# A change to a kernel

A Trainium2 kernel in Tile. Each change is traced through the code before it is run; then its result is given, and at the end why.

## The inputs

From the reference program:

~~~python
kernel_name = 'mk_prb_d1_jaxref_r2_1632b0'
~~~

The reference program's inputs, by name, type and shape:

~~~text
L0_attn_x: float32 [8, 1024, 512]
L0_attn_wq: float32 [512, 16, 32]
L0_attn_wk: float32 [512, 16, 32]
L0_attn_wv: float32 [512, 16, 32]
L0_attn_wo: float32 [512, 512]
L0_attn_omega: float32 [128, 32]
L0_attn_ln1_g: float32 [512]
L0_attn_ln1_b: float32 [512]
L0_attn_w1: float32 [512, 2048]
L0_attn_b1: float32 [2048]
L0_attn_w2: float32 [2048, 512]
L0_attn_b2: float32 [512]
L0_attn_ln2_g: float32 [512]
L0_attn_ln2_b: float32 [512]
L0_ffn_W_r: float32 [512, 512]
L0_ffn_W_k: float32 [512, 512]
L0_ffn_W_v: float32 [512, 512]
L0_ffn_mu_r: float32 [512]
L0_ffn_mu_k: float32 [512]
~~~

## The kernel

This version passes the check below.

~~~python
import heapq
import math
from contextlib import ExitStack
from itertools import islice
import concourse.bass as bass
import concourse.tile as tile
from concourse import mybir
from concourse._compat import with_exitstack
F32 = mybir.dt.float32
F16 = mybir.dt.float16
I32 = mybir.dt.int32
AF = mybir.ActivationFunctionType
ALU = mybir.AluOpType
AX = mybir.AxisListType
PSUM = bass.MemoryType.PSUM
DRAM = bass.MemoryType.DRAM
NB, S, D = 8, 1024, 512
H, HK, M = 16, 32, 128
FF = 2048
NG = 4
BLK = 512
XO = 16
NBK = NB * S // BLK
SX = 4.0
SW = 256.0
SV = 4.0
SU = 16.0
SG = 16.0
SKA = 4.0
KSC = 32.0 ** -0.25
EPSP = 0.375
LNA = math.log(EPSP / (1e-6 * 128.0 ** 0.5))
ZSUM = 2.0 ** 8
BF16 = mybir.dt.bfloat16
QLO = ['p', 'v', 'p', 'v']
BF16 = mybir.dt.bfloat16
NU = NB * 8
KPOOL = {"v", "skk", "e2", "ekh", "ekl", "kvp0", "kvp1", "kvp2", "kvp3", "kvb0", "kvb1", "kvb2", "kvb3",
         "xt", "nbL", "mvL", "mxk", "bik", "nsqk", "kvr", "kvz", "eps"}
CPOOL = {"xb", "mx4", "xs", "df", "xm", "kr", "rsg"}
QPOOL = {"xq", "skq", "eq", "pq", "nm", "rc", "ot", "oT", "mxq", "biq", "nsqq", "zq", "epq", "w1s"}
U2_BUFS = 6
WPOOL = {"v": 4, "q": 1}
LASTF = 10
CM0 = 7
TK = 72.55
TQ = 72.6
TC = 78.8
TM = 81.6
QT = (0.68, 0.77, 0.86, 0.95)
QDT = (0.27, 0.49)
QDF = (0.45, 0.75)
QF = (0.10, 0.30, 0.52, 0.90)
@with_exitstack
def block_kernel(ctx, tc, x, wq, wk, wv, wo, om3, ln1_g, ln1_b, w1, b1, w2, b2,
                 ln2_g, ln2_b, wr, wkk, wvv, mu_r, mu_k, out):
    nc = tc.nc
    dram = ctx.enter_context(tc.tile_pool(name="dram", bufs=1, space=DRAM))
    xn_d = [dram.tile([128, D], F32, name=f"xnd{i}") for i in range(NB * 8)]
    xt_d = [dram.tile([128, 2, 4, BLK], F16, name=f"xtd{i}") for i in range(NBK)]
    w1_d = [dram.tile([128, 2, 4, 128], F16, name=f"w1d{i}") for i in range(16)]
    w2_d = [dram.tile([128, 2, 512], F16, name=f"w2d{i}") for i in range(16)]
    z_d = [dram.tile([128, NG, 2, 4, 33], F16, name=f"zd{i}") for i in range(NB)]
    ep_d = [dram.tile([128, NG, 4, 33], F32, name=f"epd{i}") for i in range(NB)]
    ff_d = [dram.tile([128, D], F32, name=f"ffd{i}") for i in range(NB * 8)]
    pmm = ctx.enter_context(tc.tile_pool(name="pmm", bufs=2, space=PSUM))
    mem = {"n": 0}
    def mmt(shape, name):
        mem["n"] += 1
        if "px" in mem and mem["n"] % 3 == 0:
            return mem["px"].tile(shape, F32, name=name, tag="mm")
        return pmm.tile(shape, F32, name=name, tag="mm")
    wp = ctx.enter_context(tc.tile_pool(name="wA", bufs=1))
    sp = ctx.enter_context(tc.tile_pool(name="spA", bufs=2))
    low = ExitStack()
    early = ExitStack()
    proj = ExitStack()
    last = ExitStack()
    qctx = ExitStack()
    mctx = ExitStack()
    pools = {}
    P = {}
    pin = {"pe": None}
    def open_k():
        pools["wk"] = early.enter_context(tc.tile_pool(name="wK", bufs=1, side="right"))
        pools["k"] = early.enter_context(tc.tile_pool(name="spK", bufs=2, side="right"))
    def open_c():
        pools["wc"] = low.enter_context(tc.tile_pool(name="wC", bufs=1))
        pools["c"] = low.enter_context(tc.tile_pool(name="spC", bufs=2))
    def open_q():
        early.close()
        pools["wq"] = qctx.enter_context(tc.tile_pool(name="wQ", bufs=1, side="right"))
        pools["q"] = qctx.enter_context(tc.tile_pool(name="spQ", bufs=2, side="right"))
    def open_m():
        low.close()
        pools["wm"] = mctx.enter_context(tc.tile_pool(name="wM", bufs=1))
        pools["m"] = mctx.enter_context(tc.tile_pool(name="spM", bufs=2))
    def open_p():
        mem["px"] = proj.enter_context(tc.tile_pool(name="pmx", bufs=1, space=PSUM))
        pac = proj.enter_context(tc.tile_pool(name="pac", bufs=1, space=PSUM))
        ppj = proj.enter_context(tc.tile_pool(name="ppj", bufs=2, space=PSUM, side="right"))
        P["pj"] = (ppj, "pj", [128, 2, 4, 128])
        P["ac"] = (pac, "ac", [128, 512])
        mem["ac"] = pst("kac", "ac")
    def after(ins, name):
        tc.add_manual_dep(
            ins, name, mybir.DependencyInfo(mybir.DependencyClass.NoSync, mybir.DependencyReason.DATA),
            reason="issue order",
        )
    def chained(key, r):
        if key in pin:
            if pin[key]:
                after(r.ins, pin[key])
            pin[key] = r.ins.name
        return r
    def mm(*a, **k):
        return chained("pe", nc.tensor.matmul(*a, **k))
    def mm3(ps, stat, mov, sel_s, sel_m):
        n = 0
        for c in range(4):
            for a, w in ((0, 0), (0, 1), (1, 0)):
                mm(ps, sel_s(stat[a], c), sel_m(mov[w], c), start=(n == 0), stop=(n == 11))
                n += 1
    def tail_banks():
        pin["ex"] = None
        proj.close()
        del mem["px"]
        pS = last.enter_context(tc.tile_pool(name="pS", bufs=2, space=PSUM, reuse_waits="tile"))
        P["pj"] = (pS, "pS", [128, 1, 4, 128])
        P["ac"] = (pS, "pS", [128, 512])
        mem["acc"] = mctx.enter_context(
            tc.tile_pool(name="pacc", bufs=4, space=PSUM, side="right", reuse_waits="tile")
        )
    def end_banks():
        last.close()
        mem["pw"] = mctx.enter_context(tc.tile_pool(name="pw", bufs=2, space=PSUM, reuse_waits="tile"))
    def st(shape, dt, name, bufs=2, tag=None):
        tag = tag or name
        pool = pools["k"] if tag in KPOOL else pools["c"] if tag in CPOOL else pools["q"] if tag in QPOOL else sp
        return pool.tile(shape, dt, name=name, tag=tag, bufs=bufs)
    def sm_(shape, dt, name, bufs=2, tag=None):
        return pools["m"].tile(shape, dt, name=name, tag=tag or name, bufs=bufs)
    def pst(name, k):
        pool, tag, shape = P[k]
        return pool.tile(shape, F32, name=name, tag=tag)
    def pac_t(name, n, pat=None, at=None, **kw):
        t = pst(name, "ac")[:, 0:n] if at is None else mem["ac"][:, at:at + n]
        return t.rearrange(pat, **kw) if pat else t
    class Pinned:
        def __init__(self, eng, key):
            self.eng, self.key = eng, key
            pin[key] = None
        def __getattr__(self, nm):
            f = getattr(self.eng, nm)
            return lambda *a, **k: chained(self.key, f(*a, **k))
    dve, act, gps, spq = (
        Pinned(nc.vector, "dve"), Pinned(nc.scalar, "act"), Pinned(nc.gpsimd, "gps"), Pinned(nc.sync, "spq")
    )
    def us(t):
        return t / 15.4
    def stats(pool, t, mv, tag, bufs=2):
        bst = pool.tile([128, 6], F32, name="bst" + tag, tag="bst" + tag, bufs=bufs)
        dve.bn_stats(bst, t)
        dve.bn_aggr(mv, bst)
    def rsqrt(pool, mv, eps, tag, scale=1.0, bufs=2):
        n = mv.shape[1]
        def sm(nm):
            return pool.tile([128, n], F32, name=nm + tag, tag=nm + tag, bufs=bufs)
        v = sm("va")
        dve.tensor_scalar(v, mv[:, :, 1], eps, None, ALU.add)
        y = sm("rs")
        yi = y.bitcast(I32)
        dve.tensor_scalar(yi, v.bitcast(I32), 1, None, ALU.logical_shift_right)
        dve.tensor_scalar(yi, yi, -1, 0x5F3759DF, ALU.mult, ALU.add)
        w = sm("nw")
        dve.tensor_tensor(w, v, y, ALU.mult)
        dve.tensor_tensor(w, w, y, ALU.mult)
        dve.scalar_tensor_tensor(w, w, -10.0 / 3.0, w, ALU.add, ALU.mult)
        dve.scalar_tensor_tensor(y, w, 5.0, y, ALU.add, ALU.mult)
        kap = -3.0 * scale / 16.0
        dve.scalar_tensor_tensor(w, v, kap * 9.0 / 64.0, y, ALU.mult, ALU.mult)
        dve.tensor_tensor(w, w, y, ALU.mult)
        dve.scalar_tensor_tensor(y, w, -3.0 * kap, y, ALU.add, ALU.mult)
        return y
    def ln_stats(pool, ts, eps, tag, scale=1.0, bufs=2):
        n = len(ts)
        mv = pool.tile([128, n, 2], F32, name="mv" + tag, tag="mv" + tag, bufs=bufs)
        for i, t in enumerate(ts):
            stats(pool, t, mv[:, i, :], tag, bufs)
        y = rsqrt(pool, mv, eps, tag, scale, bufs)
        return [(mv[:, i, 0:1], y[:, i:i + 1]) for i in range(n)]
    ones16 = wp.tile([128, 128], F16)
    gps.memset(ones16, 1.0)
    zmean = wp.tile([128, 128], BF16)
    gps.memset(zmean, 1.0 / ZSUM)
    epsc = wp.tile([128, 1], F32)
    gps.memset(epsc, EPSP)
    oms = wp.tile([96, 128], F16)
    mur = wp.tile([128, 4], F32)
    muk = wp.tile([128, 4], F32)
    def consts():
        o3 = sp.tile([96, 128], F32, tag="e", bufs=4, name="o3")
        spq.dma_start(out=o3, in_=om3)
        omf = sp.tile([96, 128], F16, tag="e", bufs=4, name="omf")
        act.activation(omf, o3, AF.Copy, scale=SU)
        oml = sp.tile([96, 128], F16, tag="e", bufs=4, name="oml")
        dve.scalar_tensor_tensor(oml, o3, SU, omf, ALU.mult, ALU.subtract)
        dve.tensor_copy(oms[0:64, :], omf[0:64, :])
        dve.tensor_copy(oms[64:96, :], oml[64:96, :])
        spq.dma_start(out=mur, in_=mu_r)
        spq.dma_start(out=muk, in_=mu_k)
    W = {}
    WSRC = {"v": wv, "k": wk, "q": wq, "fk": wkk, "fr": wr, "fv": wvv, "o": wo}
    def load_w(nm):
        pool = pools["wk"] if nm in "vk" else wp if nm == "q" else pools["wq"] if nm == "o" else pools["wc"]
        wh = pool.tile([128, 4, 512], F16, name="wh" + nm)
        wl = pool.tile([128, 4, 512], F16, name="wl" + nm)
        W[nm] = (wh, wl)
        n = 4 if nm == "v" else 2
        for c0 in range(0, 4, n):
            sts = []
            for c in range(c0, c0 + n):
                t = sp.tile([128, 512], F32, name="wst", tag="e", bufs=4)
                spq.dma_start(out=t, in_=WSRC[nm][c * 128:(c + 1) * 128, :])
                sts.append(t)
            yield 0.35
            for c, t in zip(range(c0, c0 + n), sts):
                act.activation(wh[:, c, :], t, AF.Copy, scale=SW)
                if nm in WPOOL and c < WPOOL[nm]:
                    act.activation(t, t, AF.Copy, scale=SW)
                    gps.tensor_tensor(wl[:, c, :], t, wh[:, c, :], ALU.subtract)
                else:
                    dve.scalar_tensor_tensor(wl[:, c, :], t, SW, wh[:, c, :], ALU.mult, ALU.subtract)
                yield 0.1
    xblk = {}
    xbt = {}
    xst = {}
    xts = {}
    xmv = {}
    vt = {}
    stk = {}
    kst = {}
    nrm = {}
    qst = {}
    kvp = {}
    kvz = {}
    ots = {}
    zq = {}
    xq = {}
    def Lx(i):
        xt = xts[i] = st([128, D], F32, "xt", 6)
        spq.dma_start(out=xt, in_=x[i * 128:(i + 1) * 128, :])
    def Ls(i):
        n, k = divmod(i, 4)
        if k == 0:
            xmv[n] = st([128, 4, 2], F32, "mvL", 2)
        stats(pools["k"], xts[i], xmv[n][:, k, :], "L")
    def Lr(n):
        mv = xmv[n]
        y = rsqrt(pools["k"], mv, 1e-5, "L", SX)
        nb = st([128, 4], F32, "nbL", 2)
        dve.scalar_tensor_tensor(nb, mv[:, :, 0], -1.0, y, ALU.mult, ALU.mult)
        xst[n] = (nb, y)
    def Ln(b, j):
        blk = j // 4
        i = b * 8 + j
        if j % 4 == 0:
            xb = st([128, 2, 4, XO + BLK], F16, "xb", 3)
            if blk == 0:
                gps.memset(xb[:, :, :, XO - 1:XO], 0.0)
            else:
                gps.tensor_copy(
                    xb[:, :, :, XO - 1:XO], xbt[b, blk - 1][:, :, :, XO + BLK - 1:XO + BLK]
                )
            xbt[b, blk] = xb
            xblk[b, blk] = (xb[:, 0], xb[:, 1])
        xb = xbt[b, blk]
        tt = slice((j % 4) * 128 + XO, (j % 4) * 128 + XO + 128)
        xt = xts.pop(i)
        nb, rs = xst[i // 4]
        act.activation(xt, xt, AF.Identity, bias=nb[:, i % 4:i % 4 + 1], scale=rs[:, i % 4:i % 4 + 1])
        yield us(0.65)
        hl = st([128, 2, D], F16, "u2", U2_BUFS)
        act.copy(hl[:, 0, :], xt)
        yield us(0.75)
        gps.tensor_tensor(hl[:, 1, :], xt, hl[:, 0, :], ALU.subtract)
        yield us(2.6)
        spq.dma_start(
            out=xb[:, :, :, tt], in_=hl.rearrange("p z (c k) -> p (z c) k", c=4), transpose=True
        )
        spq.dma_start(out=xn_d[i], in_=xt)
    def xstore(b, blk):
        spq.dma_start(out=xt_d[b * 2 + blk], in_=xbt[b, blk][:, :, :, XO:XO + BLK])
    def V(b, j):
        xp = xblk[b, j // 4]
        tt = slice((j % 4) * 128 + XO, (j % 4) * 128 + XO + 128)
        ps = mmt([128, 512], "psv")
        mm3(ps, xp, W["v"], lambda t, c: t[:, c, tt], lambda t, c: t[:, c, :])
        p3 = ps.rearrange("p (h k) -> p h k", h=H)
        sc = SV / (SX * SW)
        yield us(2.7)
        v = st([128, H, 65], F16, "v", 7)
        vt[b, j] = v
        gps.memset(v[:, :, 32:33], 1.0)
        act.activation(v[:, :, 0:32], p3, AF.Copy, scale=sc)
        yield us(1.5)
        dve.scalar_tensor_tensor(v[:, :, 33:65], p3, sc, v[:, :, 0:32], ALU.mult, ALU.subtract)
    def proj_a(kind, b, u):
        blk, g = divmod(u, NG)
        ps = mmt([128, 512], "psu")
        gs = slice(g * 128, (g + 1) * 128)
        if kind == "k":
            mov, tsl = xblk[b, blk], slice(XO, XO + BLK)
        else:
            if g == 0:
                xq[b, blk] = st([128, 2, 4, BLK], F16, "xq", 1)
                spq.dma_start(out=xq[b, blk], in_=xt_d[b * 2 + blk])
            t = xq[b, blk]
            mov, tsl = (t[:, 0], t[:, 1]), slice(0, BLK)
        mm3(ps, W[kind], mov, lambda t, c: t[:, c, gs], lambda t, c: t[:, c, tsl])
        sc = KSC * SU / (SX * SW)
        if kind == "k":
            yield us(2.65)
        u2 = st([128, 2, BLK], F16, "u2", U2_BUFS)
        act.activation(u2[:, 0, :], ps, AF.Copy, scale=sc)
        if kind == "k":
            yield us(1.2)
        dve.scalar_tensor_tensor(u2[:, 1, :], ps, sc, u2[:, 0, :], ALU.mult, ALU.subtract)
        if kind == "k":
            yield us(1.2)
        ud = dram.tile([128, 2, BLK], F16, name="ud", tag="ud" + kind, bufs=8)
        spq.dma_start(out=ud, in_=u2)
        stk[kind, b, u] = ud
        uT = st([128, 2, 4, 128], F16, "u2", U2_BUFS)
        spq.dma_start(out=uT, in_=u2.rearrange("p z (t k) -> p (z t) k", t=4), transpose=True)
        nrm[kind, b, u] = uT
    def norm(kind, b, u):
        uT = nrm[kind, b, u]
        uu = st([128, 4, 4, 32], F32, "e", 4)
        gps.tensor_tensor(uu.rearrange("p t h k -> p t (h k)"), uT[:, 0], uT[:, 1], ALU.add)
        uu = uu.rearrange("p t h k -> p (t h) k")
        if kind == "k":
            yield us(4.0)
        act.activation(uu, uu, AF.Square, scale=1.0 / SU)
        if kind == "k":
            yield us(6.0)
        sq = st([128, 16], F32, "sq")
        dve.tensor_reduce(sq, uu, AX.X, ALU.add)
        nsq = st([128, 16], F32, "nsq" + kind, 3)
        dve.tensor_scalar(nsq, sq, -0.5, LNA, ALU.mult, ALU.add)
        nrm[kind, b, u] = nsq
    def proj_l(kind, b, u):
        ud = stk[kind, b, u]
        sk = st([96, 4, BLK], F16, "sk" + kind, 2)
        for r, z in ((0, 0), (32, 1), (64, 0)):
            spq.dma_start(
                out=sk[r:r + 32, :, :], in_=ud[:, z, :].rearrange("(j k) t -> k j t", j=4)
            )
        stk[kind, b, u] = sk
    def exps(kind, b, u, t0, nt, e):
        sk, nsq = stk[kind, b, u], nrm[kind, b, u]
        pj = pst("pj", "pj")
        for w in range(nt):
            for h in range(4):
                mm(
                    pj[:, w, h, :], sk[:, h, (t0 + w) * 128:(t0 + w + 1) * 128], oms, start=True, stop=True
                )
        n = nt * 4
        mx = st([128, n], F32, "mx" + kind, 4)
        dve.tensor_reduce(mx, pj[:, 0:nt].rearrange("p w h m -> p (w h) m"), AX.X, ALU.max)
        bi = st([128, n], F32, "bi" + kind, 4)
        dve.scalar_tensor_tensor(
            bi, mx, -1.0 / (SU * SU), nsq[:, t0 * 4:t0 * 4 + n], ALU.mult, ALU.add
        )
        for w in range(nt):
            for h in range(4):
                chained("ex", act.activation(
                    e[:, w, h, :], pj[:, w, h, :], AF.Exp, bias=bi[:, w * 4 + h:w * 4 + h + 1],
                    scale=1.0 / (SU * SU),
                ))
    def KB(b, u, p):
        sk, nsq = stk["k", b, u], nrm["k", b, u]
        e = st([128, 2, 4, 128], F32, "e2", 2)
        pj = pst("pj", "pj")
        for w in range(2):
            for h in range(4):
                mm(
                    pj[:, w, h, :], sk[:, h, (p * 2 + w) * 128:(p * 2 + w + 1) * 128], oms, start=True, stop=True
                )
        yield us(1.0)
        mx = st([128, 8], F32, "mxk", 4)
        dve.tensor_reduce(mx, pj.rearrange("p w h m -> p (w h) m"), AX.X, ALU.max)
        yield us(1.3)
        bi = st([128, 8], F32, "bik", 4)
        dve.scalar_tensor_tensor(bi, mx, -1.0 / (SU * SU), nsq[:, p * 8:p * 8 + 8], ALU.mult, ALU.add)
        yield us(1.5 if p == 0 else 4.4)
        for w in range(2):
            for h in range(4):
                act.activation(
                    e[:, w, h, :], pj[:, w, h, :], AF.Exp, bias=bi[:, w * 4 + h:w * 4 + h + 1],
                    scale=1.0 / (SU * SU),
                )
            yield us(1.45)
        eh = st([128, 2, 4, 128], F16, "ekh", 3)
        el = st([128, 2, 4, 128], F16, "ekl", 3)
        act.activation(eh, e, AF.Identity, bias=epsc)
        yield us(5.5)
        dve.scalar_tensor_tensor(el, e, EPSP, eh, ALU.add, ALU.subtract)
        kst[b, u, p] = (eh, el)
    def KC(b, u):
        blk, g = divmod(u, NG)
        ac = pac_t("ackv", 260, "p (h k) -> p h k", at=0, h=4)
        for t in range(4):
            eh, el = kst[b, u, t // 2]
            v = vt[b, blk * 4 + t]
            for h in range(4):
                hh = g * 4 + h
                mm(
                    ac[:, h, :], eh[:, t % 2, h, :], v[:, hh, :], start=(t == 0 and h == 0), stop=False,
                    skip_group_check=True,
                )
                mm(
                    ac[:, h, 0:33], el[:, t % 2, h, :], v[:, hh, 0:33], start=False,
                    stop=(t == 3 and h == 3), skip_group_check=True,
                )
        yield us(2.5)
        if blk == 0:
            kp = st([128, 4, 65], F32, f"kvp{g}", 1)
            dve.tensor_copy(kp, ac)
            kvp[b, g] = kp
        else:
            kt = kvp[b, g]
            dve.tensor_tensor(kt, kt, ac, ALU.add)
        if blk:
            zb = st([128, 4], BF16, f"kvb{g}", 1)
            dve.tensor_copy(zb, kt[:, :, 32:33].rearrange("p h o -> p (h o)"))
            yield us(0.9)
            gps.tensor_tensor(kt[:, :, 0:32], kt[:, :, 0:32], kt[:, :, 33:65], ALU.add)
            kvz[b, g] = (kt, zb)
    def KD(b, g):
        kt, zb = kvz[b, g]
        sm = pac_t("acs", 4, at=500)
        mm(sm, zmean, zb, start=True, stop=True)
        yield us(8.6)
        rz = st([128, 4], F32, "kvr", 2)
        dve.reciprocal(rz, sm)
        kn = kt[:, :, 0:33]
        dve.tensor_tensor(kn, kn, rz[:, :, None].to_broadcast([128, 4, 33]), ALU.mult)
        z = st([128, 2, 4, 33], F16, "kvz", 2)
        dve.tensor_copy(z[:, 0], kn)
        dve.tensor_tensor(z[:, 1], kn, z[:, 0], ALU.subtract)
        kvz[b, g] = z
    def KE(b, g):
        z = kvz[b, g]
        sm = pac_t("acs", 132, "p (h k) -> p h k", at=320, h=4)
        mm(sm, ones16, z[:, 0], start=True, stop=False)
        mm(sm, ones16, z[:, 1], start=False, stop=True)
        yield us(1.3)
        ep = st([128, 4, 33], F32, "eps", 2)
        act.activation(ep, sm, AF.Copy, scale=EPSP)
        yield us(2.5)
        spq.dma_start(out=z_d[b][:, g], in_=z)
        spq.dma_start(out=ep_d[b][:, g], in_=ep)
    mixd = {}
    kact = {}
    rr = {}
    def mix(bk, p):
        b, blk = divmod(bk, 2)
        hh, ll = xblk[b, blk]
        if p == 0:
            mixd[bk] = {nm: st([128, 2, 4, BLK], F16, "mx4", 4) for nm in "kr"}
        xm = {nm: st([128, 2, BLK], F32, "xm", 2) for nm in "kr"}
        o = XO - 1
        for w in range(2):
            c = p * 2 + w
            xs = st([128, BLK + 1], F32, "xs", 1)
            gps.tensor_tensor(xs, hh[:, c, o:o + BLK + 1], ll[:, c, o:o + BLK + 1], ALU.add)
            yield us(1.5)
            df = st([128, BLK], F32, "df", 1)
            gps.tensor_tensor(df, xs[:, 1:BLK + 1], xs[:, 0:BLK], ALU.subtract)
            yield us(4.0)
            for nm, mu in (("k", muk), ("r", mur)):
                dve.scalar_tensor_tensor(
                    xm[nm][:, w], df, mu[:, c:c + 1], xs[:, 0:BLK], ALU.mult, ALU.add
                )
                yield us(1.2)
        yield us(1.2)
        cs = slice(p * 2, p * 2 + 2)
        for nm in "kr":
            m = mixd[bk][nm]
            act.copy(m[:, 0, cs, :], xm[nm])
            yield us(3.2)
            dve.tensor_tensor(m[:, 1, cs, :], xm[nm], m[:, 0, cs, :], ALU.subtract)
            yield us(0.4)
    def ffn_k(bk, d):
        if d == 0:
            kact[bk] = st([128, 2, 4, BLK], F16, "kx4", 4, "mx4")
        k4 = kact[bk]
        m = mixd[bk]["k"]
        ps = mmt([128, BLK], "psk")
        ds = slice(d * 128, (d + 1) * 128)
        mm3(ps, W["fk"], (m[:, 0], m[:, 1]), lambda t, c: t[:, c, ds], lambda t, c: t[:, c, :])
        yield us(3.2)
        kr = st([128, BLK], F32, "kr", 2)
        act.activation(kr, ps, AF.Relu, scale=SKA ** 0.5 / (SX * SW))
        yield us(0.8)
        act.activation(kr, kr, AF.Square)
        yield us(0.8)
        act.copy(k4[:, 0, d, :], kr)
        yield us(0.8)
        gps.tensor_tensor(k4[:, 1, d, :], kr, k4[:, 0, d, :], ALU.subtract)
    def ffn_r(bk, t):
        m = mixd[bk]["r"]
        ps = mmt([128, 512], "psr")
        tt = slice(t * 128, (t + 1) * 128)
        mm3(ps, (m[:, 0], m[:, 1]), W["fr"], lambda a, c: a[:, c, tt], lambda a, c: a[:, c, :])
        yield us(3.2)
        r = st([128, 512], F32, "rsg", 2)
        act.activation(r, ps, AF.Tanh, scale=0.5 / (SX * SW))
        rr[bk, t] = r
    def ffn_o(bk, t):
        k4 = kact[bk]
        ps = mmt([128, 512], "psf")
        tt = slice(t * 128, (t + 1) * 128)
        mm3(ps, (k4[:, 0], k4[:, 1]), W["fv"], lambda a, c: a[:, c, tt], lambda a, c: a[:, c, :])
        yield us(3.2)
        r = rr[bk, t]
        dve.scalar_tensor_tensor(r, r, 1.0, ps, ALU.add, ALU.mult)
        yield us(4.2)
        spq.dma_start(out=ff_d[bk * 4 + t], in_=r)
    def QB(b, u, t):
        if t == 0:
            qst[b, u] = []
        if u == 0 and t == 0:
            z = st([128, NG, 2, 4, 33], F16, "zq", 2)
            spq.dma_start(out=z, in_=z_d[b])
            ep = st([128, NG, 4, 33], F32, "epq", 2)
            spq.dma_start(out=ep, in_=ep_d[b])
            zq[b] = (z, ep)
        e = st([128, 1, 4, 128], F32, "e", 4)
        exps("q", b, u, t, 1, e)
        e = e[:, 0]
        eq = st([128, 2, 4, 128], F16, "eq", 3)
        act.copy(eq[:, 0], e)
        eng = nc.vector if QLO[t] == "v" else nc.gpsimd
        eng.tensor_tensor(eq[:, 1], e, eq[:, 0], ALU.subtract)
        pq = st([128, 2, 4, 128], F16, "pq", 4)
        spq.dma_start(out=pq, in_=eq.rearrange("p z h m -> p (z h) m"), transpose=True)
        qst[b, u].append(pq)
    def QD(b, u, p):
        blk, g = divmod(u, NG)
        zt, et = zq[b]
        z, ep = zt[:, g], et[:, g]
        if p == 0:
            ots[b, u] = st([128, 4, 128], F32, "ot", 2)
        ot = ots[b, u]
        ac = pac_t("acn", 264, "p (w h k) -> p w h k", w=2, h=4)
        for w in range(2):
            pq = qst[b, u][p * 2 + w]
            for h in range(4):
                for a, c in ((0, 0), (0, 1), (1, 0)):
                    mm(
                        ac[:, w, h, :], pq[:, a, h, :], z[:, c, h, :], start=(a + c == 0), stop=(a == 1),
                        skip_group_check=True,
                    )
        nm = st([128, 2, 4, 33], F32, "nm", 2)
        dve.tensor_tensor(
            nm.rearrange("p w h k -> p w (h k)"),
            ac.rearrange("p w h k -> p w (h k)"),
            ep.rearrange("p h k -> p (h k)")[:, None, :].to_broadcast([128, 2, 132]),
            ALU.add,
        )
        rc = st([128, 8], F32, "rc", 3)
        dve.reciprocal(rc, nm[:, :, :, 32:33].rearrange("p w h o -> p (w h o)"))
        dve.tensor_tensor(
            ot[:, p * 2:p * 2 + 2, :].rearrange("p w (h k) -> p (w h) k", h=4),
            nm[:, :, :, 0:32].rearrange("p w h k -> p (w h) k"),
            rc[:, :, None].to_broadcast([128, 8, 32]),
            ALU.mult,
        )
    def QE(b, u):
        ot = ots[b, u]
        o2 = st([128, 2, 4, 128], F16, "u2", U2_BUFS)
        act.copy(o2[:, 0], ot)
        gps.tensor_tensor(o2[:, 1], ot, o2[:, 0], ALU.subtract)
        oT = st([128, 2, 4, 128], F16, "oT", 6)
        spq.dma_start(out=oT, in_=o2.rearrange("p z t k -> p (z t) k"), transpose=True)
        ots[b, u] = (oT[:, 0], oT[:, 1])
    x1T = {}
    x1s = {}
    gel = {}
    accs = {}
    w1t = {}
    cst = {}
    w2t = {}
    def bvec(src, name):
        t = pools["wm"].tile([128, D], F32, name=name, tag=name, bufs=1)
        spq.dma_start(out=t, in_=src[None, :].to_broadcast([128, D]))
        cst[name] = t
    def mlp_consts():
        bvec(ln1_g, "g1")
        bvec(ln1_b, "be1")
        b1t = cst["b1"] = pools["wm"].tile([128, 16], F32, name="b1t")
        spq.dma_start(out=b1t, in_=b1)
        bvec(b2, "bb2")
        w2t[0] = pools["wm"].tile([128, 16, 512], F16, name="w2h")
        w2t[1] = pools["wm"].tile([128, 16, 512], F16, name="w2l")
    def split_mlp(k):
        fc = k // 2
        stg = st([128, 512], F32, "e", 4)
        if k % 2 == 0:
            src = w1[:, fc * 128:(fc + 1) * 128].rearrange("(c p) k -> p c k", p=128)
            dst = w1_d[fc].rearrange("p z c k -> p z (c k)")
            spq.dma_start(out=stg.rearrange("p (c k) -> p c k", c=4), in_=src)
        else:
            dst = w2_d[fc]
            spq.dma_start(out=stg, in_=w2[fc * 128:(fc + 1) * 128, :])
        yield us(4.5)
        hl = st([128, 2, 512], F16, "u2", U2_BUFS)
        act.activation(hl[:, 0], stg, AF.Copy, scale=SW)
        yield us(0.8)
        act.activation(stg, stg, AF.Copy, scale=SW)
        yield us(0.8)
        gps.tensor_tensor(hl[:, 1], stg, hl[:, 0], ALU.subtract)
        yield us(4.0)
        spq.dma_start(out=dst, in_=hl)
    def get_w1(n, fc):
        t = w1t[n, fc] = st([128, 2, 4, 128], F16, "w1s", 4)
        spq.dma_start(out=t, in_=w1_d[fc])
    def load_w2(fc):
        for z in range(2):
            spq.dma_start(out=w2t[z][:, fc, :], in_=w2_d[fc][:, z])
    XSC = SV * SW
    def O(n, t):
        b, blk = divmod(n, 2)
        i = n * 4 + t
        xn = sm_([128, D], F32, "xn", 2)
        spq.dma_start(out=xn, in_=xn_d[i])
        ps = mmt([128, 512], "pso")
        o4 = [[ots[b, blk * 4 + c][z] for c in range(4)] for z in range(2)]
        mm3(ps, o4, W["o"], lambda a, c: a[c][:, t, :], lambda t, c: t[:, c, :])
        x1 = sm_([128, D], F32, "x1", 10)
        dve.scalar_tensor_tensor(x1, xn, XSC / SX, ps, ALU.mult, ALU.add)
        x1s.setdefault(n, []).append(x1)
    def stats1(n):
        x1s[n] = list(zip(x1s[n], ln_stats(pools["m"], x1s[n], 1e-6 * XSC * XSC, "P", bufs=2)))
    def pre(n, t):
        if t == 0:
            x1T[n] = sm_([128, 2, 4, BLK], F16, "x1b", 2)
        tt = slice(t * 128, (t + 1) * 128)
        x1, (mean, rs) = x1s[n][t]
        dve.scalar_tensor_tensor(x1, x1, mean, cst["g1"], ALU.subtract, ALU.mult)
        dve.scalar_tensor_tensor(x1, x1, rs, cst["be1"], ALU.mult, ALU.add)
        hl = st([128, 2, D], F16, "u2", U2_BUFS)
        act.activation(hl[:, 0, :], x1, AF.Copy, scale=SX)
        dve.scalar_tensor_tensor(hl[:, 1, :], x1, SX, hl[:, 0, :], ALU.mult, ALU.subtract)
        spq.dma_start(
            out=x1T[n][:, :, :, tt], in_=hl.rearrange("p z (c k) -> p (z c) k", c=4), transpose=True
        )
        gps.tensor_tensor(x1, x1, cst["bb2"], ALU.add)
    def mlp1(n, fc):
        if "pw" in mem and fc % 2:
            ps = mem["pw"].tile([128, BLK], F32, name="psw1", tag="w1")
        else:
            ps = mmt([128, BLK], "psw0")
        w, xt = w1t[n, fc], x1T[n]
        mm3(ps, (w[:, 0], w[:, 1]), (xt[:, 0], xt[:, 1]), lambda a, c: a[:, c, :], lambda a, c: a[:, c, :])
        g = sm_([128, BLK], F32, "g", 2)
        chained("ex", act.activation(
            g, ps, AF.Gelu, scale=1.0 / (SX * SW), bias=cst["b1"][:, fc:fc + 1]
        ))
        if n == NBK - 1 and fc >= LASTF:
            gg = st([128, 2, BLK], F16, "gg", 6, "oT")
        else:
            gg = sm_([128, 2, BLK], F16, "gg", 5)
        dve.tensor_scalar(gg[:, 0], g, SG, None, ALU.mult)
        dve.scalar_tensor_tensor(gg[:, 1], g, SG, gg[:, 0], ALU.mult, ALU.subtract)
        gel[n, fc] = gg
    def mlp2(n, fc, ts=range(4)):
        gg = gel[n, fc]
        for t in ts:
            if fc == 0:
                accs[n, t] = mem["acc"].tile([128, 512], F32, name="acc", tag="acc")
            a = accs[n, t]
            tt = slice(t * 128, (t + 1) * 128)
            mm(a, gg[:, 0, tt], w2t[0][:, fc, :], start=(fc == 0), stop=False)
            mm(a, gg[:, 0, tt], w2t[1][:, fc, :], start=False, stop=False)
            mm(a, gg[:, 1, tt], w2t[0][:, fc, :], start=False, stop=(fc == 15))
    fins = {}
    def fin_a(n, tt=range(4)):
        for t in tt:
            y = x1s[n][t][0]
            dve.scalar_tensor_tensor(y, accs[n, t], 1.0 / (SG * SW), y, ALU.mult, ALU.add)
            fins[n, t] = y
    def fin_s(n, tt=range(4)):
        if n == 0:
            bvec(ln2_g, "g2")
            bvec(ln2_b, "be2")
        ys = [fins[n, t] for t in tt]
        for t, y, ms in zip(tt, ys, ln_stats(pools["m"], ys, 1e-6, "F", bufs=2)):
            fins[n, t] = (y, *ms)
    def fin_b(n, t):
        y, mean, rs = fins[n, t]
        i = n * 4 + t
        f = sm_([128, 512], F32, "xf", 3)
        spq.dma_start(out=f, in_=ff_d[i])
        xi = sm_([128, 512], F32, "xf", 3)
        spq.dma_start(out=xi, in_=x[i * 128:(i + 1) * 128, :])
        gps.tensor_tensor(xi, xi, cst["be2"], ALU.add)
        dve.scalar_tensor_tensor(xi, f, 0.5 / (SKA * SW), xi, ALU.mult, ALU.add)
        dve.scalar_tensor_tensor(y, y, mean, cst["g2"], ALU.subtract, ALU.mult)
        dve.scalar_tensor_tensor(y, y, rs, xi, ALU.mult, ALU.add)
        spq.dma_start(out=out[i * 128:(i + 1) * 128, :], in_=y)
    ev = []
    def at(tau, f, *a):
        ev.append((tau, len(ev), f, a))
    def unpin():
        for key in ("act", "dve", "gps", "spq"):
            pin.pop(key, None)
    open_k()
    open_c()
    open_p()
    at(-8.0, load_w, "v")
    at(-3.2, load_w, "k")
    at(-3.6, consts)
    for nm, tau in (("fk", 1.6), ("fr", 3.2), ("fv", 4.8)):
        at(tau, load_w, nm)
    for i in range(NU):
        b, u = divmod(i, 8)
        at(i - 5 + us(0.5) if i > 5 else -9, Lx, i)
        at(i - 4 + us(4.9) if i > 3 else -7, Ls, i)
        if u % 4 == 0:
            at(i - 1 + us(7.3) if i else -6, Lr, i // 4)
        at(i + us(3.3) if i > 3 else -5 + 0.1 * i, Ln, b, u)
        if u % 4 == 3:
            at(i + 1.5, xstore, b, u // 4)
        at(i + 3 + us(9.45), V, b, u)
        at(i + 4 + us(2.56), proj_a, "k", b, u)
        at(i + 4 + us(10.6), proj_l, "k", b, u)
        at(i + 4 + us(12.6), norm, "k", b, u)
        at(i + 5 + us(9.0), KB, b, u, 0)
        at(i + 5 + us(14.56), KB, b, u, 1)
        at(i + 7 + us(7.7), KC, b, u)
        if u >= 4:
            at(i + 8 + us(2.53), KD, b, u - 4)
            at(i + 9 + us(7.65 if b < NB - 1 else 0.0), KE, b, u - 4)
    GR = [("k", 0), ("k", 1), ("k", 2), ("k", 3), ("r", 0), ("r", 1), ("o", 0), ("o", 1), ("r", 2),
          ("r", 3), ("o", 2), ("o", 3)]
    spots = [c + us(o) for c in range(CM0, CM0 + 71) for o in (0.0, 5.12, 12.0)]
    spots = [t for k, t in enumerate(spots) if k % 10 != 9]
    for bk in range(NBK):
        for k, (nm, a) in enumerate(GR):
            tau = spots[bk * 12 + k]
            if k == 0:
                for p in range(2):
                    at(tau - 2.9 + 1.3 * p, mix, bk, p)
            at(tau, {"k": ffn_k, "r": ffn_r, "o": ffn_o}[nm], bk, a)
    for k in range(32):
        at(12.3 + 1.5 * k, split_mlp, k)
    at(TK, unpin)
    at(TK, open_q)
    at(TQ - 4.95, load_w, "q")
    at(TQ + 2.05, load_w, "o")
    for i in range(NU):
        b, u = divmod(i, 8)
        s = TQ + i
        e = 0.45 if 0 < i < TM - TQ else 0
        at(s + 0.31 - e, proj_a, "q", b, u)
        at(s + 0.32 - e, proj_l, "q", b, u)
        at(s + 0.96 - e, norm, "q", b, u)
        for t in range(4):
            at(s + 1 + (QT if s + 1 >= TM else QF)[t], QB, b, u, t)
        for p in range(2):
            at(s + 2 + (QDT if s + 2 >= TM else QDF)[p], QD, b, u, p)
        at(s + 2.60 + (0.2 if s + 2 < TM else 0), QE, b, u)
    at(TC, open_m)
    at(TC, mlp_consts)
    at(TM - 0.05, tail_banks)
    at(TM + 4 * NBK - 5.0, end_banks)
    for n in range(NBK):
        for t in range(4):
            at(TQ + 4 * n + 6 + (t // 2 if n else 0.3 * (t // 2)) + 0.50 + 0.01 * (t % 2), O, n, t)
            at(TQ + 4 * n + (8.1 if n else 7.3) + 0.15 * t, pre, n, t)
        at(TQ + 4 * n + (7.9 if n else 7.2), stats1, n)
        for fc in range(16):
            s = TM + 4 * n + fc // 4
            tau = s + (0.0, 0.09, 0.40, 0.58)[fc % 4]
            if n == 0:
                at(tau - 1.0 if fc > 3 else TM - 5.0 + fc, get_w1, n, fc)
                at(tau - 0.8, load_w2, fc)
            else:
                at(tau - 0.4, get_w1, n, fc)
            at(tau, mlp1, n, fc)
            if n == NBK - 1 and fc >= LASTF:
                continue
            k = fc % 4
            if k == 0:
                at(s + 0.78, mlp2, n, fc)
            elif k == 1:
                at(s + 0.87, mlp2, n, fc)
            else:
                at(s + 1 + (0.18, 0.70)[k - 2], mlp2, n, fc)
        if n < NBK - 1:
            at(TM + 4 * n + 4.705, fin_a, n)
            at(TM + 4 * n + 5.10, fin_s, n)
            for t in range(4):
                at(TM + 4 * n + 5.2 + 0.2 * t, fin_b, n, t)
        else:
            for t in range(4):
                for fc in range(LASTF, 16):
                    at(TM + 4 * n + 4.0 + 0.1 * t, mlp2, n, fc, (t,))
                at(TM + 4 * n + 4.0 + 0.1 * t, fin_a, n, (t,))
                at(TM + 4 * n + 4.0 + 0.1 * t, fin_s, n, (t,))
                at(TM + 4 * n + 4.0 + 0.1 * t, fin_b, n, t)
    todo = [(tau, k, f, a) for tau, k, f, a in ev]
    heapq.heapify(todo)
    seq = len(ev)
    while todo:
        tau, k, f, a = heapq.heappop(todo)
        g = f(*a) if callable(f) else f
        if g is not None:
            d = next(g, None)
            if d is not None:
                heapq.heappush(todo, (tau + d, seq, g, ()))
                seq += 1
    last.close()
    mctx.close()
    qctx.close()
_INS = [
    "x", "wq", "wk", "wv", "wo", "om3", "ln1_g", "ln1_b", "w1", "b1", "w2", "b2",
    "ln2_g", "ln2_b", "wr", "wkk", "wvv", "mu_r", "mu_k",
]
def kernel(**inputs):
    import numpy as np
    import concourse.bacc as bacc
    from concourse.bass_utils import run_bass_kernel_spmd
    a = {k: np.asarray(v) for k, v in inputs.items()}
    A = lambda n: a["L0_attn_" + n]
    Fn = lambda n: a["L0_ffn_" + n]
    data = {
        "x": A("x").reshape(NB * S, D),
        "wq": A("wq").reshape(D, D),
        "wk": A("wk").reshape(D, D),
        "wv": A("wv").reshape(D, D),
        "wo": A("wo"),
        "om3": np.concatenate([A("omega").T] * 3, axis=0),
        "ln1_g": A("ln1_g"),
        "ln1_b": A("ln1_b"),
        "w1": A("w1"),
        "b1": A("b1").reshape(16, 128).T,
        "w2": A("w2"),
        "b2": A("b2"),
        "ln2_g": A("ln2_g"),
        "ln2_b": A("ln2_b"),
        "wr": Fn("W_r").T,
        "wkk": Fn("W_k").T,
        "wvv": Fn("W_v").T,
        "mu_r": Fn("mu_r").reshape(4, 128).T,
        "mu_k": Fn("mu_k").reshape(4, 128).T,
    }
    nc = bacc.Bacc("TRN2", target_bir_lowering=False, num_devices=1)
    arrays, args = {}, []
    for name in _INS:
        v = np.ascontiguousarray(data[name])
        arrays[f"in_{name}"] = v
        args.append(
            nc.dram_tensor(f"in_{name}", v.shape, mybir.dt.from_np(v.dtype), kind="ExternalInput").ap()
        )
    args.append(nc.dram_tensor("out_0", (NB * S, D), F32, kind="ExternalOutput").ap())
    with tile.TileContext(nc, schedule_with_timeline_sim=True) as tc:
        block_kernel(tc, *args)
    r = run_bass_kernel_spmd(nc, [arrays], core_ids=[0])
    return r.results[0]["out_0"].reshape(NB, S, D)
~~~

## The check

Each version is built for the chip and then run in the instruction-level simulator with its race detector on. The run must end, and the outputs must be finite and agree with the reference within bounds. A version can fail by a data race, a semaphore race, a deadlock, NaN or inf, wrong values, a read of memory that it has not written, or a refusal by the build. The simulator fills memory that was never written with NaN and refuses most reads of bytes that still belong to an earlier tile. Tile gives a tile its slot at its first write; tiles of one tag take their slots in the order in which the code first writes them, while other ready work may be reordered; a deadlock over slots is found when the kernel is built.

## Change 1, to the kernel above

~~~diff
--- before.py
+++ after.py
@@ -42,7 +42,7 @@
 U2_BUFS = 6
 WPOOL = {"v": 4, "q": 1}
 LASTF = 10
-CM0 = 7
+CM0 = 6
 TK = 72.55
 TQ = 72.6
 TC = 78.8
@@ -746,8 +746,8 @@
             at(i + 9 + us(7.65 if b < NB - 1 else 0.0), KE, b, u - 4)
     GR = [("k", 0), ("k", 1), ("k", 2), ("k", 3), ("r", 0), ("r", 1), ("o", 0), ("o", 1), ("r", 2),
           ("r", 3), ("o", 2), ("o", 3)]
-    spots = [c + us(o) for c in range(CM0, CM0 + 71) for o in (0.0, 5.12, 12.0)]
-    spots = [t for k, t in enumerate(spots) if k % 10 != 9]
+    spots = [c + us(o) for c in range(CM0, CM0 + 72) for o in (0.0, 5.12, 12.0)]
+    spots = [t for k, t in enumerate(spots) if k % 9 != 8]
     for bk in range(NBK):
         for k, (nm, a) in enumerate(GR):
             tau = spots[bk * 12 + k]
~~~

### Trace

1. Hunks in order.
   - Hunk 1: `CM0 = 7` becomes 6. It moves the start of the channel-mix schedule: `mix`, `ffn_k`, `ffn_r`, `ffn_o`, with tags `xb`, `mx4`, `xs`, `df`, `xm`, `kr`, `rsg` and PSUM tag `mm`.
   - Hunk 2: the cell range grows from 71 to 72, and the dropped spot goes from every tenth to every ninth. This sets the `tau` of those same events. No shape, pool or engine changes.

2. Length of `spots`. NBK = 8*1024/512 = 16, and `GR` has 12 entries, so the highest index is 191. New: 72*3 = 216, less 24 (k%9==8) = 192. Old: 213 - 21 = 192. The indexing stays inside the list.

3. The last trip. Raw k=215 is dropped (215%9=8), so the last spot is k=214: cell 6+71 = 77, offset us(5.12) = 0.332, giving 77.33. `ffn_o` there yields 3.2 and 4.2, ending at about 77.81. `open_m` closes the `low` pools at TC = 78.8, so every use of a C-pool tile is traced before the close.

4. Are the weights written before the earliest FFN use? `load_w("fk")` starts at 1.6 and takes 2*(0.35+0.2), so about 2.7, before `ffn_k(0,0)` at 6.0. `fr` starts at 3.2 and is finished by 4.3; the first `ffn_r` is spot 4 (cell 7, 7.33). `fv` ends near 5.9; the first `ffn_o` is spot 6 (cell 8). `muk` and `mur` come from `consts` at -3.6. All of these precede their readers.

5. Rotation of `mx4`, 4 slots, order k0,r0,x0,k1,r1,x1,k2. k1 takes slot 3, and r1 takes slot 0 after `ffn_k(0,3)`. x1 takes slot 1 after `ffn_r(0,3)` at spot 9, and k2 takes slot 2 after `ffn_o(0,3)` at spot 11. Each awaited reader is traced earlier, because `mix` keeps its offset of 2.9 before its block while blocks are 4.5 cells apart. No slot cycle arises from this tag.

6. Is `mix` traced after the `Ln` events that fill its `xb`? `mix` reads `hh[:, c, o:o + BLK + 1]` with o=15, that is columns 15..527, on its very first step. Column group 400..527 is written by the fourth token tile's transpose DMA, `out=xb[:, :, :, tt]`.
   - bk=0: `mix(0,0)` at 6.0-2.9 = 3.1. For i<=3 `Ln` starts at -5+0.1i and finishes near -4.44. Fine.
   - bk=1: filtered index 12. Raw 8 is dropped, so index 8 is raw 9 and index 12 is raw 13. Cell = 6 + 13//3 = 10, 13%3 = 1, offset 0.3325, tau = 10.3325. `mix(1,0)` starts at 7.4325.
   - `Ln(0,7)`, i=7: start 7+us(3.3) = 7.2143. After us(0.65): 7.2565. After us(0.75): 7.3052. After us(2.6): 7.4740. Only this last step issues the transposing DMA into columns 400..527.

7. Comparison: 7.4325 < 7.4740, so the heap pops `mix(1,0)` first. Its opening step has no yield before `gps.tensor_tensor(xs, hh[:, c, o:o + BLK + 1], ...)`, with c=0. The add is therefore traced before the DMA that produces its last 128 columns. Tile derives dependencies from trace order, so the later DMA waits for the read (write-after-read) and the read waits for nothing that fills those bytes.

8. Do those bytes hold anything older? `xb` has 3 buffers; block 0 takes the first and block 1 the second, its first use. Pool `spC` is opened before any event runs and no earlier tile lived in its space. `gps.tensor_copy` writes only column 15, and `Ln(0,4)` to `Ln(0,6)` write columns 16..399. Columns 400..527 of chunk 0, in both high and low halves, were never written and hold the NaN fill.

9. Previous setting: raw 13 with cell 7+4 = 11 gave 11.3325-2.9 = 8.4325, well after 7.4740. The constant change alone removes that margin.

10. Other blocks. bk=2: raw 27, cell 15, `mix` at 12.1 against `Ln` finishing at 11.474; fine. For bk=15: index 180 is raw 202, cell 73, 73.33-2.9 = 70.43 against 63.474. The margin grows by about half a cell per block. `mix(1,1)` begins at 8.73, after the DMA. In `mix(1,0)`, w=1 reads about 0.51 later, near 7.95, also after it. Only the c=0 read of block 1 is early.

11. Weighing: counts, weights, slots and closing times hold. One read is certain, in program order, to precede its producer: the GpSimd add for `xs` of block 1, over columns never written. NaN would flow on through `df`, `xm` and `mx4` into the FFN, but the unwritten read is met first. The forecast is a failure by a read of memory that was never written.

Verdict before the run: it reads memory that it has not written, or goes out of bounds (chance of passing: 3 in 100).

### Result

The version read memory that it had not written, or went out of bounds.

~~~text
RuntimeError: Attempt to read data for sbuf tensor xb_524 (id: 81) accessed memory that's partially uninitialized
~~~

## Trying a fix

Steps 6 to 8 found it: `xb_524`, "partially uninitialized", is likely block 1's `xb`, read by `mix(1,0)` at 7.4325 before the transpose at 7.4740. `CM0 = 6` exposed it. The repair must start `mix` later; shortening its 2.9 lead keeps the requested spots.

~~~diff
--- before.py
+++ after.py
@@ -754,5 +754,5 @@
             if k == 0:
                 for p in range(2):
-                    at(tau - 2.9 + 1.3 * p, mix, bk, p)
+                    at(tau - 2.8 + 1.3 * p, mix, bk, p)
             at(tau, {"k": ffn_k, "r": ffn_r, "o": ffn_o}[nm], bk, a)
     for k in range(32):
~~~

`mix(1,0)` moves to 7.5325, after 7.4740; blocks 0 and 2 start at 3.2 and 12.2, also late enough. The new risk is finishing late: the second half writes its last `k` part near tau - 0.19, before `ffn_k`, and its last `r` part near tau + 0.05, well before `ffn_r` four spots later. The 1.3 spacing, and with it the `xm` rotation, is unchanged. A slot conflict hidden by the first fault remains a small risk. Chance of passing: 90 in 100.

The patched version passed the check.

The run confirms that starting `mix` 0.1 later is enough; the patched version was not run on a chip. The patch cures the fault: the block 1 read is now traced behind the DMA that fills its bytes, by a margin of 0.0585. It gives up 0.1 of the lead of `mix` in every block, although only block 1 needed it. The try says that the repair must start `mix` later, which is too strict: an earlier start of `Ln` in its `at` call, by more than 0.0415, would also put the DMA before the read. That version was not run.

## Why change 1 failed

Tile takes dependencies from the order in which the code issues the accesses, so a read waits only for writes issued before it. The heap sets that order here, and the passing kernel was protected by its later channel-mix start alone.

A chip would be harmed too. By the code, the add takes whatever those bytes hold, and the Trainium skill (DMA: Bandwidth & Descriptors) makes the completion semaphore the sign that data has landed; the add waits for none from this DMA, which itself waits for the add.

The trace in hindsight. The forecast was right. Step 7 decided it by comparing the two times, and step 8 showed that no older tile or write covers the bytes; both hold. The message's "partially" agrees with step 8, since the tile had other columns written. It also bears out the choice of an unwritten read over NaN spreading into an output.

To carry over. When a constant shifts one group of events in a kernel whose code order comes from a time heap, add up the yields of the producer up to its actual write and compare with the consumer's first read of those bytes, for the earliest blocks as well as the last.
